# A change to a kernel

A Trainium2 kernel in raw Bass. Each change is traced through the code before it is run; then its result is given, and at the end why.

## The inputs

From the reference program:

~~~python
kernel_name = 'mk_gnn_preln_d4_gnn_r8_6fb394'
~~~

The reference program's inputs, by name, type and shape:

~~~text
x: float32 [6250, 96]
src: int32 [200000]
dst: int32 [200000]
edge_attr_32: float32 [200000, 32]
L0_gnn_W1_l: float32 [96, 96]
L0_gnn_b1: float32 [96]
L0_gnn_W1_r: float32 [96, 96]
L0_gnn_W2_l: float32 [96, 96]
L0_gnn_b2: float32 [96]
L0_gnn_W2_r: float32 [96, 96]
L1_gnn_W_self: float32 [96, 96]
L1_gnn_W_neigh: float32 [96, 96]
L1_gnn_b: float32 [96]
L2_gnn_W1_msg: float32 [96, 96]
L2_gnn_W1_edge: float32 [32, 96]
L2_gnn_W1_root: float32 [96, 96]
L2_gnn_b1: float32 [96]
L2_gnn_W2_msg: float32 [96, 96]
L2_gnn_W2_edge: float32 [32, 96]
L2_gnn_W2_root: float32 [96, 96]
L2_gnn_b2: float32 [96]
L3_gnn_W1: float32 [96, 96]
L3_gnn_b1: float32 [96]
L3_gnn_W2: float32 [96, 96]
L3_gnn_b2: float32 [96]
L3_gnn_gn1_w: float32 [96]
L3_gnn_gn1_b: float32 [96]
L3_gnn_gn1_a: float32 [96]
L3_gnn_gn2_w: float32 [96]
L3_gnn_gn2_b: float32 [96]
L3_gnn_gn2_a: float32 [96]
~~~

## The kernel

This version passes the check below. Parts that the changes do not touch are left out, as marked.

~~~python
from contextlib import ExitStack
import concourse.bass as bass
from concourse import mybir
P = 128
N, E, D, DE = 6250, 200000, 96, 32
TILES = -(-N // P)
NPAD = TILES * P
GROUP = 7
GROUPS = TILES // GROUP
HALF = 16
STEP = 2 * HALF
STEPS = -(-E // (P * STEP))
SLOTS = STEPS * STEP
TAIL = E - (P - 1) * SLOTS
MAIN, REST = 112, 15
QUAD = P // DE
BIG = 3.4028235e38
PAD_NODE = 8191
SRC_BITS = 13
WIN = 8
WINDOWS = NPAD // WIN
ROW = 32
ROWS = P * SLOTS // ROW
WIN_TILES = 3
# ... lines 25 to 30 stand in the diff
A_BUFS = 4
PARTS = 3
EPS = 1e-5
WEIGHTS = ["L0_gnn_W1_l", "L0_gnn_W1_r", "L0_gnn_W2_l", "L0_gnn_W2_r", "L1_gnn_W_self",
           "L1_gnn_W_neigh", "L2_gnn_W1_msg", "L2_gnn_W1_root", "L2_gnn_W2_msg",
           "L2_gnn_W2_root", "L3_gnn_W1", "L3_gnn_W2"]
BIASES = {"L0_gnn_W1_l": "L0_gnn_b1", "L0_gnn_W2_l": "L0_gnn_b2", "L1_gnn_W_self": "L1_gnn_b",
          "L2_gnn_W1_root": "L2_gnn_b1", "L2_gnn_W2_root": "L2_gnn_b2",
          "L3_gnn_W1": "L3_gnn_b1", "L3_gnn_W2": "L3_gnn_b2"}
NORMS = ["L3_gnn_gn1_w", "L3_gnn_gn1_b", "L3_gnn_gn1_a", "L3_gnn_gn2_w", "L3_gnn_gn2_b",
         "L3_gnn_gn2_a"]
STAGES = [
# ... lines 43 to 64 left out
    ("graphnorm", 1, "h2", "x"),
]
def numbered():
    seen = {}
    for i, s in enumerate(STAGES):
# ... lines 70 to 76 stand in the diff
    def __call__(self, ins):
# ... lines 78 to 87 stand in the diff
    return how, sum(s[2] == how for s in PASSES[:k])
def build(nc, a, out):
    f32, bf16, i32, f8 = mybir.dt.float32, mybir.dt.bfloat16, mybir.dt.int32, mybir.dt.float8e4
    ALU = mybir.AluOpType
    ACT = mybir.ActivationFunctionType
    AX = mybir.AxisListType
    with ExitStack() as ctx:
        def sb(name, shape, dt=f32):
            return ctx.enter_context(nc.sbuf_tensor(name, shape, dt))
        def sem(name):
            return ctx.enter_context(nc.semaphore(name))
# ... lines 99 to 105 stand in the diff
        h = sb("h_sb", [P, TILES, D])
        h2 = sb("h2_sb", [P, TILES, D])
        agg = sb("agg_sb", [P, TILES, D])
        tmp = sb("tmp_sb", [P, TILES, D])
        node_tile = {"x": x, "h": h, "h2": h2, "agg": agg, "agg2": tmp}
        src = sb("src_sb", [P, SLOTS + STEP], i32)
        dst_f = sb("dst_f", [P, SLOTS])
        keep = sb("keep", [P, SLOTS])
        idx_stage = sb("idx_stage", [P, 2, HALF], i32)
        keep_stage = sb("keep_stage", [P, 2, HALF])
        edge_buf = sb("edge_buf", [P, 2 * HALF * (2 * D + DE)])
# ... lines 117 to 122 left out
        eaT = sb("eaT", [P, 2, HALF // QUAD, P])
        fix_row = sb("fix_row", [P, D])
        fixed = sb("fixed", [P, D])
# ... lines 126 to 152 stand in the diff
            for v in shape[1:]:
                n *= v
            size = {f32: 4, i32: 4, bf16: 2, f8: 1}[dt]
            assert at * 4 + n * size <= TILES * D * 4 and n * size % 4 == 0
            v = tile[:, :, :].rearrange("p t f -> p (t f)")[0:shape[0], at:at + n * size // 4]
            v = v if dt == f32 else v.bitcast(dt)
            names = "abcd"[:len(shape) - 1]
            if len(names) == 1:
# ... lines 161 to 183 stand in the diff
        stat = sb("stat", [P, 2, TILES])
        prev_i = sb("prev_i", [P, 1], i32)
        col = sb("col", [P, 8])
        first_i = sb("first_i", [P, 1], i32)
        start_i = sb("start_i", [P, 1], i32)
        wide = sb("wide", [P, D])
        crossT = sb("crossT", [D, P])
# ... lines 191 to 199 left out
        ps = ctx.enter_context(nc.psum_tensor("ps", [P, 8, 512], f32))
        ps_nodeT = [ps[0:D, 2 * i:2 * i + 2, :].rearrange("p b (t n) -> p (b t) n", n=P)[:, 0:GROUP, :]
                    for i in range(2)]
        ps_out = ps[:, 4:6, :].rearrange("p b (t n) -> p (b t) n", n=P)[:, 0:GROUP, 0:D]
# ... lines 204 to 233 stand in the diff
        projected = sem("projected")
        drained = sem("drained")
# ... lines 236 to 257 left out
        eaT_ready = [sem(f"eaT_ready{i}") for i in range(2)]
        edge_ready = [sem(f"edge_ready{i}") for i in range(2)]
# ... lines 260 to 265 stand in the diff
        rows_ready = sem("rows_ready")
        win_gathered = [sem(f"win_gathered{i}") for i in range(2)]
        decoded_ready = sem("decoded_ready")
        dec_turned = sem("dec_turned")
        colsT_ready = sem("colsT_ready")
        build_hot = sem("build_hot")
        cells_ready = sem("cells_ready")
        cells_copied = sem("cells_copied")
        block_stored = sem("block_stored")
        stage_free = sem("stage_free")
# ... lines 276 to 281 left out
        a_used = [sem(f"a_used{i}") for i in range(A_BUFS)]
        acc_used = sem("acc_used")
        out_stored = sem("out_stored")
        marks = sem("marks")
        EDGE_PARTS = [(0, MAIN), (MAIN, P - 1), (P - 1, P)]
        def by_tile(v):
# ... lines 288 to 294 stand in the diff
        LAST_N = N - LAST * P
        block = ctx.enter_context(nc.Block())
        @block.sync
        def _(sp):
            def load_edges(to, v, done):
                for p0, p1 in EDGE_PARTS:
                    part = v[p0 * SLOTS:min(p1 * SLOTS, E)]
                    w = part.shape[0] // (p1 - p0)
                    sp.dma_start(to[p0:p1, 0:w], part.rearrange("(p s) -> p s", s=w)).then_inc(done, 16)
            def store_running(r, hf, q, n):
                sp.wait_ge(q["scanned"][hf], r + STEPS * n + 2)
                sp.dma_start(running_rows[:, bass.ds(r * (STEP * D) + hf * HALF * D, HALF * D)],
                             run[:, hf, :, :].rearrange("p s f -> p (s f)")).then_inc(q["stored"][hf], 16)
            def load_attributes(r, hf):
                at = bass.ds(r * (STEP * DE) + hf * HALF * DE, HALF * DE)
                for p0, p1 in EDGE_PARTS:
                    v = a["edge_attr_32"][p0 * SLOTS:p1 * SLOTS, :] if p1 < P else edge_tail
                    sp.dma_start(ea[p0:p1, hf, :, :].rearrange("p s f -> p (s f)"),
                                 v.rearrange("(p s) f -> p (s f)", s=SLOTS)[:, at]).then_inc(ea_loaded[hf], 16)
            sp.sem_inc(stage_free, 1)
            sp.wait_ge(zeroed, 1)
            for i, q in enumerate(sets.values()):
                for hf in range(2):
                    sp.dma_start(running_rows[:, (2 * i + hf) * HALF * D:(2 * i + hf + 1) * HALF * D],
                                 run[:, hf, :, :].rearrange("p s f -> p (s f)")).then_inc(q["stored"][hf], 16)
            load_edges(dst_i, a["dst"], dst_loaded)
# ... lines 321 to 329 stand in the diff
                         ).then_inc(loaded, 16)
            for i, name in enumerate(WEIGHTS):
                sp.dma_start(w_all[0:D, i, :], a[name]).then_inc(loaded, 16)
                if name in BIASES:
                    sp.dma_start(w_all[D:D + 1, i, :], a[BIASES[name]].unsqueeze(0)).then_inc(loaded, 16)
            for i, name in enumerate(("L2_gnn_W1_edge", "L2_gnn_W2_edge")):
                for q in range(QUAD):
# ... lines 337 to 359 stand in the diff
                if stage[0] != "edges":
                    continue
                how, n = place(k)
                q = sets[how]
                if how == "sum":
                    with sp.If(dense):
                        with sp.Fori(0, GROUPS) as r:
                            for b in range(GROUP):
                                uses = len(range(b % A_BUFS, GROUP, A_BUFS))
                                sp.wait_ge(a_used[b % A_BUFS], r * uses + uses * GROUPS * n + b // A_BUFS + 1)
# ... lines 370 to 378 left out
                else:
# ... lines 380 to 383 left out
                    with sp.Fori(0, STEPS - 1) as r:
                        for hf in range(2):
                            store_running(r, hf, q, n)
                            sp.wait_ge(ea_turned[hf], r + STEPS * n + 1)
                            load_attributes(r + 1, hf)
                    for hf in range(2):
                        store_running(STEPS - 1, hf, q, n)
            sp.wait_ge(stage_done, len(STAGES))
            sp.dma_start(by_tile(out[0:LAST * P, :]), x[:, 0:LAST, :]).then_inc(out_stored, 16)
            sp.dma_start(out[LAST * P:N, :], x[0:LAST_N, LAST, :]).then_inc(out_stored, 16)
# ... lines 394 to 422 stand in the diff
                        pool.wait_ge(q["table_stored"], 16 * (n + 1))
                        pool.wait_ge(q["idx_ready"][hf], r + (STEPS + 1) * n + 1)
                        pool.wait_ge(q["scanned"][hf], r + STEPS * n + 1)
                        pool.sem_inc(marks, 1)
                        for s in range(HALF):
                            gather(msg[:, hf, s, :], table, idx_stage[:, hf, s:s + 1], q["gathered"][n][hf])
                for hf in range(2):
                    pool.wait_ge(q["stored"][hf], 16 * STEPS * (n + 1) + 16)
# ... lines 431 to 448 left out
        @block.scalar
        def _(act):
# ... lines 451 to 470 stand in the diff
                if stage[0] in ("norm", "graphnorm"):
                    roots += 1
# ... lines 473 to 475 left out
                elif stage[0] == "project":
                    n = len(stage[1])
                    with act.Fori(0, GROUPS) as r:
                        act.wait_ge(transposed, r + GROUPS * k + 1)
                        for j, (name, _) in enumerate(stage[1]):
                            last = act.copy(node_stage[:, j, :, :],
                                            node_tile[name][:, bass.ds(r * GROUP, GROUP), :])
                        last.then_inc(staged, 1)
                        act.wait_ge(transposed, r + GROUPS * k + 2)
                        act.wait_ge(projected, r + GROUPS * k + 1)
                        for j in range(n):
                            last = act.copy(nodeT[0:D, j, :, :], ps_nodeT[j])
                        last.then_inc(lhs_ready, 1)
                elif stage[0] == "edges" and stage[2] == "max":
                    m = place(k)[1]
                    with act.Fori(0, STEPS) as r:
                        for hf in range(2):
                            act.wait_ge(ea_turned[hf], r + STEPS * m + 1)
                            act.wait_ge(edge_ready[hf], r + STEPS * m + 1)
# ... lines 495 to 539 stand in the diff
            dense = pe.value_load(ok_i[0:1, 0:1], min_val=0, max_val=1)
            def dense_pass(n):
                pe.wait_ge(parts_ready, n + 1)
                with pe.Fori(0, GROUPS) as r:
                    for b in range(GROUP):
# ... lines 545 to 548 left out
                        pe.sem_inc(marks, 1)
                        for t in range(TILES):
                            last = pe.matmul(ps[:, b, 0:PARTS * D], a_buf[:, buf, t, :],
# ... lines 552 to 560 left out
            for i, k, stage in numbered():
# ... lines 562 to 583 left out
                elif stage[0] == "edges":
# ... lines 585 to 590 left out
                    else:
                        with pe.Fori(0, STEPS) as r:
                            for hf in range(2):
# ... lines 594 to 602 left out
                                for g in range(HALF // QUAD):
                                    last = pe.matmul(ps_edge[:, g, :], eaT[:, hf, g, :],
# ... lines 605 to 609 left out
        def _(dve):
# ... lines 611 to 613 left out
            for s in (drained, edge_used, *sets["sum"]["scanned"], *sets["max"]["scanned"]):
                dve.sem_inc(s, 1)
            dve.sem_inc(acc_used, GROUP)
            dve.sem_inc(build_hot, 1)
            def end_stage(ins, i):
                ins.then_inc(stage_done, 1)
                dve.wait_ge(stage_done, i + 1)
            def over_tiles(v):
# ... lines 622 to 630 stand in the diff
            dve.wait_ge(ready, 1)
# ... lines 632 to 645 stand in the diff
            chain(dve.tensor_copy(prev_f, prev_i[:, :]))
            chain(dve.tensor_tensor(join, dst_f[:, 0:1], prev_f, ALU.is_equal))
            chain(dve.tensor_tensor(full, dst_f[:, 0:1], dst_f[:, SLOTS - 1:SLOTS], ALU.is_equal))
            chain(dve.tensor_tensor(cross, join, full, ALU.mult))
            chain(dve.tensor_scalar(scratch, dst_f[:, :], dst_f[:, 0:1], None, ALU.is_equal, ALU.add,
                                    accum_out=first_n))
            chain(dve.tensor_tensor(first_f, start_f, first_n, ALU.add))
# ... lines 653 to 701 stand in the diff
                key = win_keys[:, par, :]
                chain(dve.tensor_scalar(d, key, SRC_BITS, None, ALU.logical_shift_right))
                chain(dve.tensor_scalar(t, key, 7, 63, ALU.logical_shift_right, ALU.bitwise_and))
                if g >= 2:
                    dve.wait_ge(dec_turned, g - 1)
                chain(dve.scalar_tensor_tensor(out=decoded[:, par, 0, :], in0=d, scalar=float(TILES), in1=t,
# ... lines 708 to 735 stand in the diff
            dve.tensor_scalar(ok_i[:, :], ps_bad, 0.0, None, ALU.is_equal).then_inc(ok_ready, 1)
            dve.wait_ge(ok_ready, 1)
# ... lines 738 to 910 left out
~~~

## The check

Each version is built for the chip and then run in the instruction-level simulator with its race detector on. The run must end, and the outputs must be finite and agree with the reference within bounds. A version can fail by a data race, a semaphore race, a deadlock, NaN or inf, wrong values, a read of memory that it has not written, or a refusal by the build. The simulator fills memory that was never written with NaN and refuses most reads of bytes that still belong to an earlier tile.

## Change 1, to the kernel above

~~~diff
--- before.py
+++ after.py
@@ -25,6 +25,7 @@
 WIN_ROWS = WIN_TILES * P // ROW
 WIN_GROUP = 112
 WIN_GROUPS = WINDOWS // WIN_GROUP
+WIN_BLOCKS = TILES // WIN_GROUPS
 QUARTER = 4
 CELLS = WIN * TILES
 MAX_COUNT = 16.0
@@ -70,7 +71,7 @@
         yield i, seen.get(s[0], 0), s
         seen[s[0]] = seen.get(s[0], 0) + 1
 PASSES = [s for s in STAGES if s[0] == "edges"]
-LOADS = 3 + 4 + len(WEIGHTS) + len(BIASES) + 2 * QUAD + len(NORMS)
+LOADS = 2 + len(WEIGHTS) + len(BIASES) + 2 * QUAD + len(NORMS)
 class Chain:
     def __init__(self, engine, sem):
         self.engine, self.sem, self.n, self.reg, self.per = engine, sem, 0, None, 0
@@ -78,10 +79,11 @@
         self.n += 1
         ins.then_inc(self.sem, 1)
         self.engine.wait_ge(self.sem, self.n if self.reg is None else self.reg * self.per + self.n)
-    def enter(self, reg, per):
-        self.reg, self.per, self.at = reg, per, self.n
+    def enter(self, reg, per, first=0):
+        self.reg, self.per, self.at, self.first = reg, per, self.n, first
+        self.n -= first * per
     def leave(self, trips):
-        assert self.n == self.at + self.per
+        assert self.n == self.at + self.per - self.first * self.per
         self.n, self.reg = self.at + self.per * trips, None
 def place(k):
     how = PASSES[k][2]
@@ -99,7 +101,8 @@
         table = nc.dram_tensor("table", (NPAD, D), f32, kind="Internal").ap()
         running = nc.dram_tensor("running", (P * SLOTS, D), f32, kind="Internal").ap()
         keys = nc.dram_tensor("keys", (ROWS, ROW), i32, kind="Internal").ap()
-        starts = nc.dram_tensor("starts", (NPAD + WIN,), i32, kind="Internal").ap()
+        sample_rows = nc.dram_tensor("sample_rows", (P, SLOTS // ROW), f32, kind="Internal").ap()
+        starts = nc.dram_tensor("starts", (NPAD + 1,), f32, kind="Internal").ap()
         adjacency = nc.dram_tensor("adjacency", (TILES, P, TILES * P // 2), bf16, kind="Internal").ap()
         edge_tail = nc.dram_tensor("edge_tail", (SLOTS, DE), f32, kind="Internal").ap()
         x = sb("x_sb", [P, TILES, D])
@@ -126,27 +129,30 @@
         chainT = sb("chainT", [D, P + 1])
         ident = sb("ident", [P, P])
         ones = sb("ones", [P, P])
-        upto = sb("upto", [P, P])
         iota_i = sb("iota_i", [P, P], i32)
         iota_b = sb("iota_b", [P, P], bf16)
-        zeros_b = sb("zeros_b", [P, P], bf16)
         over = sb("over", [P, 4 * TILES])
         neg_max = sb("neg_max", [P, 1])
         bad = sb("bad", [P, 2])
         ok_i = sb("ok_i", [P, 1], i32)
         edges_i = sb("edges_i", [1, 1], i32)
         win_i = sb("win_i", [WIN_GROUP, WIN_GROUPS], i32)
-        start_w = sb("start_w", [WIN_GROUP, WIN_GROUPS], i32)
-        next_w = sb("next_w", [WIN_GROUP, WIN_GROUPS], i32)
-        row_w = sb("row_w", [WIN_GROUP, WIN_GROUPS], i32)
+        v_w = sb("v_w", [WIN_GROUP, WIN_GROUPS])
+        v_n = sb("v_n", [P, TILES])
+        node_i = sb("node_i", [P, TILES], i32)
+        samples = sb("samples", [P, TILES])
+        firsts = sb("firsts", [P, P])
+        find_w = [sb(f"find_w{i}", [WIN_GROUP, WIN_GROUPS]) for i in range(2)]
+        find_n = [sb(f"find_n{i}", [P, TILES]) for i in range(2)]
+        idx_w = sb("idx_w", [WIN_GROUP, WIN_GROUPS], i32)
+        idx_n = sb("idx_n", [P, TILES], i32)
         need_w = sb("need_w", [WIN_GROUP, WIN_GROUPS])
         base_w = sb("base_w", [WIN_GROUP, WIN_GROUPS])
         ramp = sb("ramp", [WIN_GROUP, WIN_GROUPS, WIN_ROWS], i32)
-        row_f = sb("row_f", [WIN_GROUP, WIN_GROUPS])
         ramp_f = sb("ramp_f", [WIN_GROUP, WIN_GROUPS, WIN_ROWS])
         rows_w = sb("rows_w", [WIN_GROUP, WIN_GROUPS, WIN_ROWS], i32)
         cols = sb("cols", [P, 2, WIN_TILES, P // WIN])
-        start_n = sb("start_n", [P, TILES], i32)
+        start_n = sb("start_n", [P, TILES])
         iota_c = sb("iota_c", [P, CELLS], mybir.dt.int16)
         def inside(tile, at, shape, dt):
             n = 1
@@ -161,23 +167,23 @@
                 return v
             return v.rearrange(f"p ({' '.join(names)}) -> p {' '.join(names)}",
                                **{c: m for c, m in zip(names, shape[1:])})
-        dst_lo = inside(h2, 0, [P, SLOTS], bf16)
-        dst_hi = inside(h2, SLOTS // 2, [P, SLOTS], bf16)
-        key_i = inside(h2, SLOTS, [P, SLOTS], i32)
-        lo_hot = inside(agg, 0, [P, 2, HALF, P], bf16)
-        hi_hot = inside(agg, HALF * P, [P, 2, HALF, TILES], bf16)
-        win_keys = inside(h, 0, [WIN_GROUP, 2, WIN_TILES * P], i32)
-        win_tmp = inside(h, 2 * WIN_TILES * P, [WIN_GROUP, 2, WIN_TILES * P], i32)
-        decoded = inside(agg, 0, [WIN_GROUP, 2, 2, WIN_TILES * P], f32)
+        part_i = inside(agg, 0, [P, SLOTS], i32)
+        key_i = inside(h2, 0, [P, SLOTS], i32)
+        near_w = inside(agg, SLOTS, [WIN_GROUP, WIN_GROUPS, P], f32)
+        samples_w = inside(agg, SLOTS + WIN_GROUPS * P, [WIN_GROUP, WIN_GROUPS, SLOTS // ROW], f32)
+        keys_w = inside(agg, 2 * SLOTS, [WIN_GROUP, WIN_GROUPS, ROW], i32)
+        near_n = inside(tmp, SLOTS, [P, TILES, P], bf16)
+        samples_n = inside(x, 0, [P, TILES, SLOTS // ROW], f32)
+        keys_n = inside(x, TILES * TILES, [P, TILES, ROW], i32)
+        a_stage = inside(h, 0, [P, TILES, P], f8)
+        win_keys = inside(h, SLOTS, [WIN_GROUP, 2, WIN_TILES * P], i32)
+        win_tmp = inside(h, SLOTS + 2 * WIN_TILES * P, [WIN_GROUP, 2, WIN_TILES * P], i32)
+        decoded = inside(h, SLOTS + 4 * WIN_TILES * P, [WIN_GROUP, 2, 2, WIN_TILES * P], f32)
         colsT = inside(h2, 0, [P, 2, WIN_TILES, WINDOWS], f32)
         cell_hot = inside(tmp, 0, [P, 2, QUARTER * WIN_TILES, CELLS], bf16)
         low_hot = inside(agg, 0, [P, 2, QUARTER * WIN_TILES, P], bf16)
-        a_stage = inside(h, 0, [P, TILES, P], f8)
         junk = inside(agg, QUARTER * WIN_TILES * P, [P, 2, QUARTER * CELLS], f32)
         count = sb("count", [P, TILES])
-        total = sb("total", [P, TILES])
-        before = sb("before", [P, TILES])
-        end_f = sb("end_f", [P, TILES])
         end_i = sb("end_i", [P, TILES], i32)
         some = sb("some", [P, TILES])
         mean_scale = sb("mean_scale", [P, TILES])
@@ -204,30 +210,26 @@
         ps_outw = ps[:, 4:6, :].rearrange("p b (t n) -> p (b t) n", n=P)
         ps_eaT = [ps[:, i, :].rearrange("p (q n) -> p q n", n=P) for i in range(2)]
         ps_edge = ps[:, 2:6, 0:QUAD * D]
-        ps_dec = ps[:, 0:4, 0:WIN_TILES * WIN_GROUP].rearrange("p (b v) (k n) -> p b v k n", v=2, n=WIN_GROUP)
+        ps_dec = ps[:, 0:2 * WIN_TILES, CELLS:CELLS + WIN_GROUP].rearrange("p (v k) n -> p v k n", v=2)
         ps_cells = ps[:, :, 0:CELLS].rearrange("p (b w) c -> p b w c", b=2)
-        ps_acc = ps[:, 0:2, 0:PARTS * D]
         ps_bad = ps[:, 7, 0:1]
-        ps_count = ps[:, 6, 0:TILES]
-        ps_cum = ps[:, 6, 64:64 + TILES]
-        ps_tot = ps[:, 6, 128:128 + TILES]
+        ps_firsts = ps[:, 6, 0:P]
         ps_lastT = ps[0:D, 7, 0:P]
         ps_carry = ps[:, 7, 128:128 + D]
         ps_stat = ps[:, 7, 256:256 + D]
         stage_done = sem("stage_done")
         dve_done = sem("dve_done")
         loaded = sem("loaded")
+        src_loaded = sem("src_loaded")
+        x_loaded = sem("x_loaded")
+        nodes_found = sem("nodes_found")
         dst_loaded = sem("dst_loaded")
         zeroed = sem("zeroed")
         ready = sem("constants_ready")
         pool_made = sem("pool_made")
-        hot_ready = sem("hot_ready")
-        hot_used = sem("hot_used")
-        count_ready = sem("count_ready")
-        count_copied = sem("count_copied")
-        cum_ready = sem("cum_ready")
         wide_ready = sem("wide_ready")
         wideT_ready = sem("wideT_ready")
+        crossT_copied = sem("crossT_copied")
         staged = sem("staged")
         transposed = sem("transposed")
         lhs_ready = sem("lhs_ready")
@@ -260,6 +262,10 @@
         edge_used = sem("edge_used")
         keys_made = sem("keys_made")
         keys_stored = sem("keys_stored")
+        firsts_wide = sem("firsts_wide")
+        firsts_turned = sem("firsts_turned")
+        find_ready = sem("find_ready")
+        found = [sem(f"found{i}") for i in range(4)]
         starts_made = sem("starts_made")
         starts_stored = sem("starts_stored")
         starts_loaded = sem("starts_loaded")
@@ -288,7 +294,6 @@
             return v.rearrange("(t p) f -> p t f", p=P)
         running_rows = running.rearrange("(p s) f -> p (s f)", p=P)
         dst_i = tmp[:, :, :].bitcast(i32).rearrange("p t f -> p (t f)")[:, 0:SLOTS]
-        part_i = agg[:, :, :].bitcast(i32).rearrange("p t f -> p (t f)")[:, 0:SLOTS]
         scratch = h[:, :, :].rearrange("p t f -> p (t f)")[:, 0:SLOTS]
         valid, prev_f, join, full, cross, first_n, first_f, start_f = (col[:, i:i + 1] for i in range(8))
         LAST = TILES - 1
@@ -321,9 +326,10 @@
             with nc.allow_non_contiguous_dma(reason="one word for each partition"):
                 sp.dma_start(prev_i[1:P, :], a["dst"][SLOTS - 1:(P - 1) * SLOTS:SLOTS].unsqueeze(1)
                              ).then_inc(dst_loaded, 16)
-            load_edges(src, a["src"], loaded)
-            sp.dma_start(x[:, 0:LAST, :], by_tile(a["x"][0:LAST * P, :])).then_inc(loaded, 16)
-            sp.dma_start(x[0:LAST_N, LAST, :], a["x"][LAST * P:N, :]).then_inc(loaded, 16)
+            load_edges(src, a["src"], src_loaded)
+            sp.wait_ge(keys_made, 1)
+            sp.dma_start(keys.rearrange("(p r) c -> p (r c)", p=P), key_i).then_inc(keys_stored, 16)
+            sp.dma_start(sample_rows, samples[:, :]).then_inc(keys_stored, 16)
             sp.dma_start(edge_tail[0:TAIL, :], a["edge_attr_32"][E - TAIL:E, :]).then_inc(loaded, 16)
             sp.dma_start(edge_tail[TAIL:SLOTS, :].rearrange("(p q) f -> p (q f)", p=64),
                          run[0:64, :, :, :].rearrange("p a s f -> p (a s f)")[:, 0:(SLOTS - TAIL) * DE // 64]
@@ -337,23 +343,23 @@
                     sp.dma_start(w_edge[q * DE:(q + 1) * DE, i, q, :], a[name]).then_inc(loaded, 16)
             for i, name in enumerate(NORMS):
                 sp.dma_start(norm_p[:, i, :], a[name].unsqueeze(0).to_broadcast([P, D])).then_inc(loaded, 16)
-            sp.wait_ge(keys_made, 1)
-            sp.dma_start(keys.rearrange("(p r) c -> p (r c)", p=P), key_i).then_inc(keys_stored, 16)
+            def store_blocks(first, end):
+                with sp.Fori(first, end) as r:
+                    sp.wait_ge(cells_copied, r * 4 + 4 + 2)
+                    sp.sem_inc(marks, 1)
+                    sp.dma_start(adjacency[bass.ds(r, 1), :, :].rearrange("a p n -> (a p) n"),
+                                 a_stage.rearrange("p t n -> p (t n)").bitcast(bf16)).then_inc(block_stored, 16)
+                    sp.wait_ge(block_stored, r * 16 + 16)
+                    sp.sem_inc(stage_free, 1)
+            store_blocks(0, 6 * WIN_BLOCKS)
             sp.wait_ge(starts_made, 1)
             with nc.allow_non_contiguous_dma(reason="single words: one for each node"):
-                sp.dma_start(starts[0:NPAD].rearrange("(t p) -> p t", p=P), start_n[:, :]).then_inc(starts_stored, 16)
-                sp.dma_start(starts[NPAD:NPAD + 1].unsqueeze(0), edges_i[:, :]).then_inc(starts_stored, 16)
+                sp.dma_start(starts[1:NPAD + 1].rearrange("(t p) -> p t", p=P), find_n[1][:, :]
+                             ).then_inc(starts_stored, 16)
+                sp.dma_start(starts[0:1].unsqueeze(0), keep[0:1, 0:1]).then_inc(starts_stored, 16)
                 sp.wait_ge(starts_stored, 32)
-                for to, first in ((start_w, 0), (next_w, WIN)):
-                    sp.dma_start(to[:, :], starts[first:first + NPAD].rearrange("(g w e) -> w g e", w=WIN_GROUP, e=WIN)
-                                 [:, :, 0]).then_inc(starts_loaded, 16)
-            with sp.Fori(0, TILES) as r:
-                sp.wait_ge(cells_copied, r * 4 + 4 + 2)
-                sp.sem_inc(marks, 1)
-                sp.dma_start(adjacency[bass.ds(r, 1), :, :].rearrange("a p n -> (a p) n"),
-                             a_stage.rearrange("p t n -> p (t n)").bitcast(bf16)).then_inc(block_stored, 16)
-                sp.wait_ge(block_stored, r * 16 + 16)
-                sp.sem_inc(stage_free, 1)
+                sp.dma_start(start_n[:, :], starts[0:NPAD].rearrange("(t p) -> p t", p=P)).then_inc(starts_loaded, 16)
+            store_blocks(6 * WIN_BLOCKS, TILES)
             sp.wait_ge(ok_ready, 1)
             dense = sp.value_load(ok_i[0:1, 0:1], min_val=0, max_val=1)
             for i, k, stage in numbered():
@@ -394,29 +400,38 @@
             sp.wait_ge(out_stored, 32)
         @block.gpsimd
         def _(pool):
-            pool.memset(ident[:, :], 0.0)
-            pool.memset(upto[:, :], 1.0).then_inc(pool_made, 1)
+            pool.memset(ident[:, :], 0.0).then_inc(pool_made, 1)
             pool.wait_ge(pool_made, 1)
             pool.affine_select(out=ident[:, :], in_=ident[:, :], compare_op=ALU.not_equal, fill=1.0,
                                base=0, pattern=[[-1, P]], channel_multiplier=1)
-            pool.affine_select(out=upto[:, :], in_=upto[:, :], compare_op=ALU.is_ge, fill=0.0,
-                               base=0, pattern=[[1, P]], channel_multiplier=-1)
             pool.iota(iota_i[:, :], pattern=[[1, P]], base=0, channel_multiplier=0)
             pool.iota(iota_c[:, :], pattern=[[1, CELLS]], base=0, channel_multiplier=0)
             pool.iota(win_i[:, :], pattern=[[WIN_GROUP, WIN_GROUPS]], base=0, channel_multiplier=1)
             pool.iota(ramp[:, :, :], pattern=[[0, WIN_GROUPS], [1, WIN_ROWS]], base=0, channel_multiplier=0)
+            pool.iota(node_i[:, :], pattern=[[P, TILES]], base=1, channel_multiplier=1)
             pool.iota(start_i[:, :], pattern=[[0, 1]], base=0, channel_multiplier=SLOTS).then_inc(ready, 1)
             def gather(to, frm, idx, done):
                 pool.indirect_dma_start(to, None, frm, bass.IndirectOffsetOnAxis(ap=idx, axis=0)
                                         ).then_inc(done, 16)
+            pool.wait_ge(keys_stored, 32)
+            for i, (to, frm, idx) in enumerate(((samples_w, sample_rows, idx_w), (keys_w, keys, idx_w))):
+                pool.wait_ge(find_ready, i + 1)
+                for g in range(WIN_GROUPS):
+                    gather(to[:, g, :], frm, idx[:, g:g + 1], found[i])
             pool.wait_ge(rows_ready, 1)
-            pool.wait_ge(keys_stored, 16)
             for g in range(WIN_GROUPS):
                 if g >= 2:
                     pool.wait_ge(decoded_ready, g - 1)
                 for row in range(WIN_ROWS):
                     gather(win_keys[:, g % 2, row * ROW:(row + 1) * ROW], keys, rows_w[:, g, row:row + 1],
                            win_gathered[g % 2])
+            for i, (to, frm) in enumerate(((samples_n, sample_rows), (keys_n, keys))):
+                pool.wait_ge(find_ready, i + 3)
+                for t in range(TILES):
+                    gather(to[:, t, :], frm, idx_n[:, t:t + 1], found[i + 2])
+            pool.wait_ge(nodes_found, 1)
+            pool.dma_start(x[:, 0:LAST, :], by_tile(a["x"][0:LAST * P, :])).then_inc(x_loaded, 16)
+            pool.dma_start(x[0:LAST_N, LAST, :], a["x"][LAST * P:N, :]).then_inc(x_loaded, 16)
             def edge_pass(q, n):
                 with pool.Fori(0, STEPS) as r:
                     for hf in range(2):
@@ -451,20 +466,23 @@
             for s in (lhs_ready, *eaT_ready):
                 act.sem_inc(s, 1)
             act.sem_inc(cells_copied, 2)
+            def copy_keys(g):
+                act.wait_ge(dec_turned, g + 1)
+                act.copy(colsT[:, :, :, g * WIN_GROUP:(g + 1) * WIN_GROUP], ps_dec).then_inc(colsT_ready, 1)
+            copy_keys(0)
             for g in range(WIN_GROUPS):
-                act.wait_ge(dec_turned, g + 1)
-                act.copy(colsT[:, :, :, g * WIN_GROUP:(g + 1) * WIN_GROUP], ps_dec[:, g % 2, :, :, :]
-                         ).then_inc(colsT_ready, 1)
-            with act.Fori(0, TILES) as r:
-                act.wait_ge(stage_free, r + 1)
-                for c in range(4):
-                    cells = ps_cells[:, c % 2, :, :]
-                    act.wait_ge(cells_ready, r * 4 + c + 3)
-                    act.activation(junk[:, c % 2, :].rearrange("p (w c) -> p w c", c=CELLS), cells, ACT.Relu,
-                                   bias=neg_max[:, :], accum_out=over[:, bass.ds(r * 4 + c, 1)])
-                    act.copy(a_stage[:, :, c * 32:(c + 1) * 32].rearrange("p t (w d) -> p w d t", d=WIN),
-                             cells.rearrange("p w (d t) -> p w d t", t=TILES), saturate=False
-                             ).then_inc(cells_copied, 1)
+                if g + 1 < WIN_GROUPS:
+                    copy_keys(g + 1)
+                with act.Fori(g * WIN_BLOCKS, (g + 1) * WIN_BLOCKS) as r:
+                    act.wait_ge(stage_free, r + 1)
+                    for c in range(4):
+                        cells = ps_cells[:, c % 2, :, :]
+                        act.wait_ge(cells_ready, r * 4 + c + 3)
+                        act.activation(junk[:, c % 2, :].rearrange("p (w c) -> p w c", c=CELLS), cells, ACT.Relu,
+                                       bias=neg_max[:, :], accum_out=over[:, bass.ds(r * 4 + c, 1)])
+                        act.copy(a_stage[:, :, c * 32:(c + 1) * 32].rearrange("p t (w d) -> p w d t", d=WIN),
+                                 cells.rearrange("p w (d t) -> p w d t", t=TILES), saturate=False
+                                 ).then_inc(cells_copied, 1)
             roots = 0
             for i, k, stage in numbered():
                 act.wait_ge(stage_done, i)
@@ -495,45 +513,43 @@
                             act.copy(eaT[:, hf, :, :], ps_eaT[hf]).then_inc(eaT_ready[hf], 1)
         @block.tensor
         def _(pe):
-            for s in (transposed, projected, hot_used, *edge_ready, *a_used):
+            for s in (transposed, projected, *edge_ready, *a_used):
                 pe.sem_inc(s, 1)
             pe.sem_inc(cells_ready, 2)
             pe.wait_ge(ready, 1)
             pe.wait_ge(zeroed, 1)
-            pe.matmul(ps_count, zeros_b[:, :], zeros_b[:, 0:TILES], start=True, stop=False)
-            with pe.Fori(0, STEPS) as r:
-                for hf in range(2):
-                    pe.wait_ge(hot_ready, r * 2 + hf + 1)
-                    for s in range(HALF):
-                        last = pe.matmul(ps_count, lo_hot[:, hf, s, :], hi_hot[:, hf, s, :],
-                                         start=False, stop=False)
-                    last.then_inc(hot_used, 1)
-            pe.matmul(ps_count, zeros_b[:, :], zeros_b[:, 0:TILES], start=False, stop=True).then_inc(count_ready, 1)
-            pe.wait_ge(count_copied, 1)
-            pe.matmul(ps_cum, upto[:, :], count[:, :], start=True, stop=True)
-            pe.matmul(ps_tot, ones[:, :], count[:, :], start=True, stop=True).then_inc(cum_ready, 1)
+            pe.wait_ge(firsts_wide, 1)
+            pe.transpose(ps_firsts, firsts[:, :], ident[:, :]).then_inc(firsts_turned, 1)
             pe.wait_ge(wide_ready, 1)
             pe.transpose(ps_lastT, wide[:, :], ident[:, :]).then_inc(wideT_ready, 1)
-            for g in range(WIN_GROUPS):
+            def turn_keys(g):
                 pe.wait_ge(decoded_ready, g + 1)
-                if g >= 2:
-                    pe.wait_ge(colsT_ready, g - 1)
+                if g:
+                    pe.wait_ge(colsT_ready, g)
+                    if g >= 2:
+                        pe.wait_ge(cells_copied, 4 * WIN_BLOCKS * (g - 1) + 2)
+                else:
+                    pe.wait_ge(crossT_copied, 1)
                 for v in range(2):
                     for j in range(WIN_TILES):
-                        last = pe.transpose(ps_dec[:, g % 2, v, j, :], decoded[:, g % 2, v, j * P:(j + 1) * P],
+                        last = pe.transpose(ps_dec[:, v, j, :], decoded[:, g % 2, v, j * P:(j + 1) * P],
                                             ident[0:WIN_GROUP, 0:WIN_GROUP])
                 last.then_inc(dec_turned, 1)
-            pe.wait_ge(colsT_ready, WIN_GROUPS)
-            with pe.Fori(0, TILES) as r:
-                for c in range(4):
-                    pe.wait_ge(build_hot, r * 4 + c + 2)
-                    pe.wait_ge(cells_copied, r * 4 + c + 1)
-                    for w in range(QUARTER):
-                        for j in range(WIN_TILES):
-                            m = j * QUARTER + w
-                            last = pe.matmul(ps_cells[:, c % 2, w, :], low_hot[:, c % 2, m, :],
-                                             cell_hot[:, c % 2, m, :], start=(j == 0), stop=(j == WIN_TILES - 1))
-                    last.then_inc(cells_ready, 1)
+            turn_keys(0)
+            for g in range(WIN_GROUPS):
+                if g + 1 < WIN_GROUPS:
+                    turn_keys(g + 1)
+                pe.wait_ge(colsT_ready, min(g + 2, WIN_GROUPS))
+                with pe.Fori(g * WIN_BLOCKS, (g + 1) * WIN_BLOCKS) as r:
+                    for c in range(4):
+                        pe.wait_ge(build_hot, r * 4 + c + 2)
+                        pe.wait_ge(cells_copied, r * 4 + c + 1)
+                        for w in range(QUARTER):
+                            for j in range(WIN_TILES):
+                                m = j * QUARTER + w
+                                last = pe.matmul(ps_cells[:, c % 2, w, :], low_hot[:, c % 2, m, :],
+                                                 cell_hot[:, c % 2, m, :], start=(j == 0), stop=(j == WIN_TILES - 1))
+                        last.then_inc(cells_ready, 1)
             pe.wait_ge(bad_ready, 1)
             pe.matmul(ps_bad, ones[:, :], bad[:, 0:1], start=True, stop=True).then_inc(bad_summed, 1)
             pe.wait_ge(ok_ready, 1)
@@ -622,9 +638,9 @@
                 return v.unsqueeze(1).to_broadcast([P, TILES, D])
             def over_features(v):
                 return v.unsqueeze(2).to_broadcast([P, TILES, D])
-            for v, value in ((src, 0), (dst_i, PAD_NODE), (prev_i, -1), (zeros_b, 0.0), (ones, 1.0),
+            for v, value in ((src, 0), (dst_i, PAD_NODE), (prev_i, -1), (ones, 1.0),
                              (w_edge, 0.0), (w_all[D:D + 1, :, :], 0.0), (nodeT[D:D + 1, :, :, :], 1.0),
-                             (chainT[:, 0:1], 0.0), (edge_buf, 0.0), (bad, 0.0), (neg_max, -MAX_COUNT), (edges_i, E), (x[:, LAST, :], 0.0), (keep[:, 0:1], 0.0)):
+                             (chainT[:, 0:1], 0.0), (edge_buf, 0.0), (bad, 0.0), (neg_max, -MAX_COUNT), (keep[:, 0:1], 0.0)):
                 last = dve.memset(v if isinstance(v, bass.AP) else v[tuple(slice(None) for _ in v.shape)], value)
             last.then_inc(zeroed, 1)
             dve.wait_ge(zeroed, 1)
@@ -632,14 +648,47 @@
             chain(dve.tensor_copy(iota_b[:, :], iota_i[:, :]))
             dve.wait_ge(dst_loaded, 64)
             chain(dve.tensor_copy(dst_f[:, :], dst_i))
-            dve.wait_ge(loaded, 16 * LOADS)
+            dve.tensor_copy(firsts[:, :], dst_f[:, 0:1].to_broadcast([P, P])).then_inc(firsts_wide, 1)
+            dve.tensor_copy(samples[:, :], dst_f[:, 0:SLOTS:ROW])
+            dve.wait_ge(src_loaded, 48)
             chain(dve.tensor_scalar(part_i, dst_i, SRC_BITS, None, ALU.logical_shift_left))
             dve.tensor_tensor(key_i, part_i, src[:, 0:SLOTS], ALU.bitwise_or).then_inc(keys_made, 1)
-            dve.wait_ge(keys_made, 1)
-            chain(dve.tensor_scalar(part_i, dst_i, 7, None, ALU.arith_shift_right))
-            chain(dve.tensor_copy(dst_hi[:, :], part_i))
-            chain(dve.tensor_scalar(part_i, dst_i, P - 1, None, ALU.bitwise_and))
-            chain(dve.tensor_copy(dst_lo[:, :], part_i))
+            def below(near, table_row, v, rows):
+                shape = [near.shape[0], near.shape[1], near.shape[2]]
+                chain(dve.tensor_tensor(near, table_row, v.unsqueeze(2).to_broadcast(shape), ALU.is_lt))
+                chain(dve.tensor_reduce(rows, near, AX.X, ALU.add))
+            def find_partition(v, near, find):
+                n, g = v.shape[0], v.shape[1]
+                below(near, firsts[0:n, :].unsqueeze(1).to_broadcast([n, g, P]), v, find[0][:, :])
+                chain(dve.tensor_scalar(find[0][:, :], find[0][:, :], -1.0, 0.0, ALU.add, ALU.max))
+            def find_row(v, rows, find, idx):
+                below(rows, rows, v, find[1][:, :])
+                chain(dve.tensor_scalar(find[1][:, :], find[1][:, :], -1.0, 0.0, ALU.add, ALU.max))
+                chain(dve.scalar_tensor_tensor(out=find[0][:, :], in0=find[0][:, :], scalar=float(SLOTS // ROW),
+                                               in1=find[1][:, :], op0=ALU.mult, op1=ALU.add))
+                dve.tensor_copy(idx[:, :], find[0][:, :]).then_inc(find_ready, 1)
+            def count_below(v, rows_i, near, find):
+                chain(dve.tensor_scalar(rows_i, rows_i, SRC_BITS, None, ALU.logical_shift_right))
+                below(near, rows_i, v, find[1][:, :])
+            chain(dve.tensor_scalar(v_w[:, :], win_i[:, :], float(WIN), None, ALU.mult))
+            chain(dve.tensor_copy(v_n[:, :], node_i[:, :]))
+            dve.wait_ge(firsts_turned, 1)
+            chain(dve.tensor_copy(firsts[:, :], ps_firsts))
+            find_partition(v_w[:, :], near_w, find_w)
+            dve.tensor_copy(idx_w[:, :], find_w[0][:, :]).then_inc(find_ready, 1)
+            find_partition(v_n[:, :], near_n, find_n)
+            dve.wait_ge(found[0], 16 * WIN_GROUPS)
+            find_row(v_w[:, :], samples_w, find_w, idx_w)
+            chain(dve.tensor_copy(ramp_f[:, :, :], ramp[:, :, :]))
+            chain(dve.tensor_scalar(base_w[:, :], win_i[:, :], -float(CELLS), None, ALU.mult))
+            dve.wait_ge(found[1], 16 * WIN_GROUPS)
+            count_below(v_w[:, :], keys_w, near_w[:, :, 0:ROW], find_w)
+            chain(dve.tensor_scalar(find_w[1][:, :], find_w[1][:, :], float(ROW), None, ALU.is_ge))
+            chain(dve.tensor_tensor(find_w[0][:, :], find_w[0][:, :], find_w[1][:, :], ALU.add))
+            dve.tensor_tensor(rows_w[:, :, :], ramp_f[:, :, :],
+                              find_w[0][:, :].unsqueeze(2).to_broadcast([WIN_GROUP, WIN_GROUPS, WIN_ROWS]), ALU.add
+                              ).then_inc(rows_ready, 1)
+            dve.tensor_copy(idx_n[:, :], find_n[0][:, :]).then_inc(find_ready, 1)
             chain(dve.tensor_tensor(keep[:, 1:SLOTS], dst_f[:, 1:SLOTS], dst_f[:, 0:SLOTS - 1], ALU.is_equal))
             chain(dve.tensor_copy(start_f, start_i[:, :]))
             chain(dve.tensor_scalar(valid, start_f, float(LAST_N * SLOTS), None, ALU.is_lt))
@@ -653,49 +702,9 @@
             chain(dve.tensor_scalar(first_f, first_f, -1.0, None, ALU.add))
             chain(dve.tensor_copy(first_i[:, :], first_f))
             dve.tensor_copy(wide[:, :], cross.to_broadcast([P, D])).then_inc(wide_ready, 1)
-            with dve.Fori(0, STEPS) as r:
-                for hf in range(2):
-                    at = bass.ds(r * STEP + hf * HALF, HALF)
-                    if hf == 0:
-                        dve.wait_ge(hot_used, r * 2 + 1)
-                    dve.tensor_tensor(lo_hot[:, hf, :, :], iota_b[:, :].unsqueeze(1).to_broadcast([P, HALF, P]),
-                                      dst_lo[:, at].unsqueeze(2).to_broadcast([P, HALF, P]), ALU.is_equal)
-                    dve.tensor_tensor(hi_hot[:, hf, :, :],
-                                      iota_b[:, 0:TILES].unsqueeze(1).to_broadcast([P, HALF, TILES]),
-                                      dst_hi[:, at].unsqueeze(2).to_broadcast([P, HALF, TILES]), ALU.is_equal
-                                      ).then_inc(hot_ready, 1)
-            dve.wait_ge(count_ready, 1)
-            dve.tensor_copy(count[:, :], ps_count).then_inc(count_copied, 1)
-            dve.wait_ge(count_copied, 1)
-            dve.wait_ge(cum_ready, 1)
-            chain(dve.tensor_copy(total[:, :], ps_tot))
-            chain(dve.tensor_tensor_scan(before[:, :], ones[:, 0:TILES], total[:, :], 0.0, ALU.mult, ALU.add))
-            chain(dve.tensor_tensor(before[:, :], before[:, :], total[:, :], ALU.subtract))
-            chain(dve.tensor_tensor(end_f[:, :], before[:, :], ps_cum, ALU.add))
-            chain(dve.tensor_scalar(end_f[:, :], end_f[:, :], -1.0, 0.0, ALU.add, ALU.max))
-            chain(dve.tensor_copy(end_i[:, :], end_f[:, :]))
-            chain(dve.tensor_scalar(some[:, :], count[:, :], 0.0, None, ALU.is_gt))
-            chain(dve.tensor_scalar(mean_scale[:, :], count[:, :], 1.0, None, ALU.max))
-            chain(dve.reciprocal(mean_scale[:, :], mean_scale[:, :]))
-            chain(dve.tensor_tensor(mean_scale[:, :], mean_scale[:, :], some[:, :], ALU.mult))
             dve.wait_ge(wideT_ready, 1)
-            chain(dve.tensor_copy(crossT[:, :], ps_lastT))
-            chain(dve.tensor_tensor(before[:, :], before[:, :], ps_cum, ALU.add))
-            chain(dve.tensor_tensor(before[:, :], before[:, :], count[:, :], ALU.subtract))
-            dve.tensor_copy(start_n[:, :], before[:, :]).then_inc(starts_made, 1)
-            dve.wait_ge(starts_loaded, 32)
-            chain(dve.tensor_scalar(row_w[:, :], start_w[:, :], 5, None, ALU.arith_shift_right))
-            chain(dve.tensor_copy(row_f[:, :], row_w[:, :]))
-            chain(dve.tensor_copy(ramp_f[:, :, :], ramp[:, :, :]))
-            dve.tensor_tensor(rows_w[:, :, :], ramp_f[:, :, :],
-                              row_f[:, :].unsqueeze(2).to_broadcast([WIN_GROUP, WIN_GROUPS, WIN_ROWS]), ALU.add
-                              ).then_inc(rows_ready, 1)
-            chain(dve.scalar_tensor_tensor(out=need_w[:, :], in0=row_w[:, :], scalar=-float(ROW), in1=next_w[:, :],
-                                           op0=ALU.mult, op1=ALU.add))
-            chain(dve.tensor_scalar(need_w[:, :], need_w[:, :], float(WIN_TILES * P), None, ALU.is_gt))
-            chain(dve.tensor_reduce(bad[0:WIN_GROUP, 0:1], need_w[:, :], AX.X, ALU.max))
-            chain(dve.tensor_scalar(base_w[:, :], win_i[:, :], -float(CELLS), None, ALU.mult))
-            for g in range(WIN_GROUPS):
+            dve.tensor_copy(crossT[:, :], ps_lastT).then_inc(crossT_copied, 1)
+            def decode(g):
                 par = g % 2
                 d, t = win_tmp[:, 0, :], win_tmp[:, 1, :]
                 dve.wait_ge(win_gathered[par], 16 * WIN_ROWS * (g // 2 + 1))
@@ -708,28 +717,55 @@
                                                op0=ALU.mult, op1=ALU.add))
                 chain(dve.tensor_scalar(decoded[:, par, 0, :], decoded[:, par, 0, :], base_w[:, g:g + 1], None,
                                         ALU.add))
+                chain(dve.tensor_scalar(need_w[:, g:g + 1], decoded[:, par, 0, WIN_TILES * P - 1:WIN_TILES * P],
+                                        float(CELLS), None, ALU.is_lt))
                 chain(dve.tensor_scalar(d, key, P - 1, None, ALU.bitwise_and))
                 dve.tensor_copy(decoded[:, par, 1, :], d).then_inc(decoded_ready, 1)
                 dve.wait_ge(decoded_ready, g + 1)
-            dve.wait_ge(colsT_ready, WIN_GROUPS)
-            with dve.Fori(0, TILES) as r:
-                chain.enter(r, 1)
-                dve.wait_ge(build_hot, r * 4 + 1)
-                chain(dve.tensor_copy(cols[:, :, :, :], colsT[:, :, :, bass.ds(r * (P // WIN), P // WIN)]))
-                for c in range(4):
-                    dve.wait_ge(cells_ready, r * 4 + c + 1)
-                    for j in range(WIN_TILES):
-                        for w in range(QUARTER):
-                            dve.tensor_scalar(cell_hot[:, c % 2, j * QUARTER + w, :], iota_c[:, :],
-                                              cols[:, 0, j, c * QUARTER + w:c * QUARTER + w + 1], None, ALU.is_equal)
-                    dve.tensor_tensor(
-                        low_hot[:, c % 2, :, :].rearrange("p (j w) n -> p j w n", w=QUARTER),
-                        iota_b[:, :].unsqueeze(1).unsqueeze(1).to_broadcast([P, WIN_TILES, QUARTER, P]),
-                        cols[:, 1, :, c * QUARTER:(c + 1) * QUARTER].unsqueeze(3)
-                        .to_broadcast([P, WIN_TILES, QUARTER, P]), ALU.is_equal).then_inc(build_hot, 1)
-                chain.leave(TILES)
+            decode(0)
+            for g in range(WIN_GROUPS):
+                if g + 1 < WIN_GROUPS:
+                    decode(g + 1)
+                dve.wait_ge(colsT_ready, g + 1)
+                with dve.Fori(g * WIN_BLOCKS, (g + 1) * WIN_BLOCKS) as r:
+                    chain.enter(r, 1, g * WIN_BLOCKS)
+                    dve.wait_ge(build_hot, r * 4 + 1)
+                    chain(dve.tensor_copy(cols[:, :, :, :], colsT[:, :, :, bass.ds(r * (P // WIN), P // WIN)]))
+                    for c in range(4):
+                        dve.wait_ge(cells_ready, r * 4 + c + 1)
+                        for j in range(WIN_TILES):
+                            for w in range(QUARTER):
+                                dve.tensor_scalar(cell_hot[:, c % 2, j * QUARTER + w, :], iota_c[:, :],
+                                                  cols[:, 0, j, c * QUARTER + w:c * QUARTER + w + 1], None, ALU.is_equal)
+                        dve.tensor_tensor(
+                            low_hot[:, c % 2, :, :].rearrange("p (j w) n -> p j w n", w=QUARTER),
+                            iota_b[:, :].unsqueeze(1).unsqueeze(1).to_broadcast([P, WIN_TILES, QUARTER, P]),
+                            cols[:, 1, :, c * QUARTER:(c + 1) * QUARTER].unsqueeze(3)
+                            .to_broadcast([P, WIN_TILES, QUARTER, P]), ALU.is_equal).then_inc(build_hot, 1)
+                    chain.leave(WIN_BLOCKS)
+                if g == 4:
+                    dve.wait_ge(found[2], 16 * TILES)
+                    find_row(v_n[:, :], samples_n, find_n, idx_n)
+                if g == 5:
+                    dve.wait_ge(found[3], 16 * TILES)
+                    count_below(v_n[:, :], keys_n, samples_n[:, :, 0:ROW], find_n)
+                    dve.scalar_tensor_tensor(out=find_n[1][:, :], in0=find_n[0][:, :], scalar=float(ROW),
+                                             in1=find_n[1][:, :], op0=ALU.mult, op1=ALU.add).then_inc(starts_made, 1)
+                    dve.wait_ge(starts_made, 1)
+                    dve.memset(x[:, LAST, :], 0.0).then_inc(nodes_found, 1)
+                    chain(dve.tensor_scalar(find_n[0][:, :], find_n[1][:, :], -1.0, 0.0, ALU.add, ALU.max))
+                    chain(dve.tensor_copy(end_i[:, :], find_n[0][:, :]))
+            dve.wait_ge(starts_loaded, 16)
+            chain(dve.tensor_tensor(count[:, :], find_n[1][:, :], start_n[:, :], ALU.subtract))
+            chain(dve.tensor_scalar(some[:, :], count[:, :], 0.0, None, ALU.is_gt))
+            chain(dve.tensor_scalar(mean_scale[:, :], count[:, :], 1.0, None, ALU.max))
+            chain(dve.reciprocal(mean_scale[:, :], mean_scale[:, :]))
+            chain(dve.tensor_tensor(mean_scale[:, :], mean_scale[:, :], some[:, :], ALU.mult))
+            dve.wait_ge(loaded, 16 * LOADS)
+            dve.wait_ge(x_loaded, 32)
             dve.wait_ge(cells_copied, 4 * TILES + 2)
             dve.wait_ge(block_stored, 16 * TILES)
+            chain(dve.tensor_reduce(bad[0:WIN_GROUP, 0:1], need_w[:, :], AX.X, ALU.max))
             chain(dve.tensor_reduce(bad[:, 1:2], over[:, :], AX.X, ALU.max))
             dve.tensor_tensor(bad[:, 0:1], bad[:, 0:1], bad[:, 1:2], ALU.max).then_inc(bad_ready, 1)
             dve.wait_ge(bad_summed, 1)
~~~

### Trace

**Step 1. Hunks in order.**
- `WIN_BLOCKS = TILES // WIN_GROUPS`; `LOADS` loses five; `Chain.enter` gains `first`.
- DRAM: adds `sample_rows`; `starts` becomes f32 with NPAD+1 words.
- SBUF: `upto`, `zeros_b`, `start_w`, `next_w` and others go; `v_w`, `v_n`, `node_i`, `firsts`, `samples`, `find_w`, `find_n`, `idx_w`, `idx_n` come.
- Aliases inside `x`, `h`, `h2`, `agg`, `tmp` are redrawn.
- PSUM: `ps_dec` moves to banks 0-5, columns 392-503; `ps_firsts` is in bank 6.
- Semaphores: five go, eleven come.
- sync: keys stored early, block stores split at 42, starts exchanged between.
- gpsimd: search gathers, then the `x` load.
- scalar, tensor, vector: key turning interleaved with seven block loops; counting by search replaces counting by matmul.

**Step 2. Constants.** TILES=49, SLOTS=1568, SLOTS//ROW=49, WINDOWS=784, WIN_GROUPS=7, WIN_BLOCKS=7, CELLS=392. Seven loops of seven blocks cover 49. `loaded` now has edge_tail and its padding (2), weights, biases, 2*QUAD and norms, which equals the new `LOADS`. Source gives 3*16=48 on `src_loaded`; `x` gives 32 on `x_loaded`.

**Step 3. Does Chain still count right?** Let n0 be the count at entry of loop 0. Inside, n=n0+1 and the wait is r+n0+1; `leave(7)` gives n0+7. If loop 1 starts at M, n becomes M-7, then M-6, and at r=7 the wait is M+1. The assertion is M-6 == M+1-7. At r=48 in loop 6, with M'=entry, the wait is 48+M'-42+1=M'+7. Correct, also with the extra chained calls between loops.

**Step 4. Aliases in words of 4704.**
- `h`: a_stage 0-1568, win_keys to 2336, win_tmp to 3104, decoded to 4640. All disjoint, as they must be now that they live together. `scratch` shares only a_stage's words and is written before any block.
- `agg`: part_i 0-1568, near_w to 2464, samples_w to 2807, keys_w 3136-3360. low_hot 0-1536 and junk 1536-4672 come after `rows_ready`; ACT's junk write follows `cells_ready`, which follows DVE's `build_hot`.
- `tmp`: near_n 1568 to exactly 4704, so the assertion `<=` holds. cell_hot comes later on DVE.
- `x`: samples_n to 2401, keys_n to 3969; the LAST tile starts at 4608.
- `h2`: key_i is overwritten by colsT. ACT's first write follows dec_turned, decoded, gathered keys, and Pool's `wait_ge(keys_stored, 32)`.

**Step 5. Is the search right?** `firsts` holds dst_f[:,0] spread over columns; after the transpose every partition holds all 128 first nodes. For value v, the partition is count(first<v)-1, floored at 0; the sample row likewise. `idx = part*49+row` indexes `keys` with ROWS=6272. Then row*32+count is the number of edges below v. For `node_i` with base 1, v=node+1, so this is the node's end. For v=0, partition 0, row 0, count 0. For v=6272, the pad 8191 begins in row 6250; the row found is 6249, count 32, result 200000=E. The window path adds one when count is 32, giving row 6250, and 6250+11=6261 is within 6271.

**Step 6. Starts.** `starts[1:NPAD+1]` receives the ends and `starts[0:1]` receives keep[0,0], memset to 0; the visible write touches only keep[:,1:]. The load waits `starts_stored` 32, and `count` waits `starts_loaded` 16. All sides are f32, so the HWDGE does not cast. The old `end_i` value, end-1 floored at zero, is reproduced.

**Step 7. Operand legality.** near_n is bf16 but holds 0 or 1, and its reduction writes f32 `find_n[0]`. `tensor_tensor(near, rows_i, v, is_lt)` mixes int32 and f32 inputs. The VectorE section of the Trainium skill says compute is fp32 with integer operands converted, exact below 2^24; node numbers fit. Only one input of any new operation is in PSUM.

**Step 8. The overflow test.** decoded is (dst-8w)*49+tile. The last slot below 392 means slot 383 still belongs to the window, so the window needs at least 384 slots. The former test was above 384; at exactly 384 the general path is taken, which gives the same sums. All seven `need_w` columns are written before the reduction.

**Step 9. Can `ps_dec` collide with `ps_cells`?** They share banks 0-5, and the Trainium skill's PSUM section makes two engines in one bank and quadrant an error. `turn_keys(G)` for G>=2 waits cells_copied 28(G-1)+2. At G=2, loop 0 has made 28 copies over the initial 2, so 30 is exact. At G=6 it needs 142=5*28+2. Conversely loop g waits colsT_ready min(g+2,7), so ACT's read of group g+1 is over before any cell matmul. Group 1 waits colsT_ready 1. In bank 7, `turn_keys(0)` waits `crossT_copied`. The DVE read of bank 6 is chained before `wide_ready`. No cell accumulation is open when transposes clear bits.

**Step 10. colsT shared by ACT and DVE.** While DVE loop g reads columns 16r to 16r+15, that is 112g to 112g+111, ACT may write 112(g+1) onward. The bytes are disjoint although the spans interleave. DVE waits colsT_ready g+1.

**Step 11. Progress.** `find_ready` runs 1 (idx_w), 2 (row), 3 (idx_n), 4 (after loop 4); Pool waits 1, 2, then 3, 4. Pool's group 6 needs decoded_ready 5, made before loop 3, so samples_n is fetched before DVE waits `found[2]`. After block 41, SP has given stage_free 43; ACT can run block 42. SP then needs `starts_made`, which DVE makes after loop 5 and `found[3]`, with no need of block 42. Then SP stores block 42. No cycle. Of the loads, SP's early `keys_made` wait needs only dst and src, both issued before it.

**Step 12. Reuse of indices and same-engine reads.** idx_w is rewritten after found[0]=112; idx_n after found[2]=784. win_keys is refetched after decoded_ready g-1. crossT has no own wait on DVE, but the colsT_ready wait carries it through PE's `crossT_copied`. `samples` is written before the in-order operation that increments `keys_made`.

**Step 13. The late `x` load.** Is anything reading `x` before it lands? Pool waits `nodes_found`, on a memset issued after the chained searches finished. DVE waits x_loaded 32 before bad_ready, and PE and SP wait ok_ready. ACT waits only stage_done 0 at stage 0. If that stage were a projection of `x`, ACT could copy early; the stage list is left out. The kernel name says pre-norm, and a norm starts on DVE. This stays a residual doubt, not a printed fault.

**Step 14. Space.** New tiles add 1800 bytes and removed ones 1468, so the sizes grow by 332 bytes per partition; the total cannot be formed. Semaphores grow by six.

**Step 15. Forecast.** No printed fault was found. The riskiest new access is PE's transpose into banks that ACT drains, closed by `pe.wait_ge(cells_copied, 4 * WIN_BLOCKS * (g - 1) + 2)`. The remaining risk is the hidden first stage and hidden uses of removed names. A pass is expected.

Verdict before the run: it passes the check (chance of passing: 82 in 100).

### Result

The version passed the check.

## Why change 1 passed

A near version failed with a data race:

~~~text
PsumBankConflict: PSUM bank conflict (core 0): PE WRITE(ps) and the earlier Activation READ(ps) both use PSUM bank 0, partitions 0-31, and nothing orders them: the earlier instruction is Activation instruction #2 and engine PE is only synchronized with Activation instructions through #1.
Prior Instruction I-3337 : ACT TensorCopy wait:S[dec_turned]>=2 out=[dt.float32@h2_sb_set+112:[[4704, 128], [784, 6], [1, 112]]] in=[dt.float32@ps_set+392:[[4096, 128], [512, 6], [1, 112]]]  update:S[colsT_ready]++1
[cut]
~~~

From that version to this one:

~~~diff
--- before.py
+++ after.py
@@ -352,5 +352,5 @@
                     sp.wait_ge(block_stored, r * 16 + 16)
                     sp.sem_inc(stage_free, 1)
-            store_blocks(0, 5 * WIN_BLOCKS)
+            store_blocks(0, 6 * WIN_BLOCKS)
             sp.wait_ge(starts_made, 1)
             with nc.allow_non_contiguous_dma(reason="single words: one for each node"):
@@ -360,5 +360,5 @@
                 sp.wait_ge(starts_stored, 32)
                 sp.dma_start(start_n[:, :], starts[0:NPAD].rearrange("(t p) -> p t", p=P)).then_inc(starts_loaded, 16)
-            store_blocks(5 * WIN_BLOCKS, TILES)
+            store_blocks(6 * WIN_BLOCKS, TILES)
             sp.wait_ge(ok_ready, 1)
             dense = sp.value_load(ok_i[0:1, 0:1], min_val=0, max_val=1)
@@ -527,4 +527,6 @@
                 if g:
                     pe.wait_ge(colsT_ready, g)
+                    if g >= 2:
+                        pe.wait_ge(cells_copied, 4 * WIN_BLOCKS * (g - 1) + 2)
                 else:
                     pe.wait_ge(crossT_copied, 1)
@@ -538,4 +540,5 @@
                 if g + 1 < WIN_GROUPS:
                     turn_keys(g + 1)
+                pe.wait_ge(colsT_ready, min(g + 2, WIN_GROUPS))
                 with pe.Fori(g * WIN_BLOCKS, (g + 1) * WIN_BLOCKS) as r:
                     for c in range(4):
@@ -741,8 +744,8 @@
                             .to_broadcast([P, WIN_TILES, QUARTER, P]), ALU.is_equal).then_inc(build_hot, 1)
                     chain.leave(WIN_BLOCKS)
-                if g == 2:
+                if g == 4:
                     dve.wait_ge(found[2], 16 * TILES)
                     find_row(v_n[:, :], samples_n, find_n, idx_n)
-                if g == 3:
+                if g == 5:
                     dve.wait_ge(found[3], 16 * TILES)
                     count_below(v_n[:, :], keys_n, samples_n[:, :, 0:ROW], find_n)
~~~

Keys and cells shared PSUM banks before too, but now their phases are interleaved. `ps_dec` takes columns 392 to 503 of banks 0 to 5, beside `ps_cells` in columns 0 to 391, and PE writes both while ACT drains both. Disjoint columns do not help. The message reports a conflict by bank and partitions, and the Trainium skill's PSUM page says two engines in one bank and quadrant at once collide.

In the near version PE had no wait between `turn_keys(1)` and loop 0. The named ACT read waits `dec_turned` >= 2 and writes h2 at offset 112, so it is the copy of group 1. PE was synchronized with ACT only through #1, the copy of group 0, by `pe.wait_ge(colsT_ready, g)` at g = 1. The unnamed PE write is likely loop 0's first cell matmul. Its `cells_copied` wait of 1 is met by the initial increment of 2, and the `build_hot` wait reaches ACT only through `colsT_ready` 1.

`pe.wait_ge(colsT_ready, min(g + 2, WIN_GROUPS))` now demands 2 before loop 0.

The reverse order, transposes of group G over cells that ACT still reads, is closed by `pe.wait_ge(cells_copied, 4 * WIN_BLOCKS * (g - 1) + 2)`, which asks for 30 at G = 2 and 142 at G = 6. Removing that line alone was not run. The old kernel finished all key copies before any cell matmul.

On a chip. No chip run of this version is shown, and a pass in the simulator leaves that open.

The trace in hindsight. The forecast was right. Step 9 decided it: it derived both directions of the bank sharing, including "loop g waits colsT_ready min(g+2,7)", the wait whose absence the near run exposes. Step 15 ranked the `cells_copied` guard as riskiest; the near message instead concerns the `colsT_ready` one. Recounted: 30 and 142 in step 9, the `stage_free` value 43 in step 11, and 1800 against 1468 bytes in step 14. The pass settles, for the simulator, step 13's doubt about an early read of `x` (the stage list is left out), step 14's unformed space total and step 15's doubt about hidden uses of removed names.

To carry over. When two phases that used to run one after the other are interleaved over shared PSUM banks, check both directions: where the two share a bank and quadrant, the new writer needs a wait that covers another engine's last read of the other phase's data, whatever columns each uses, and initial semaphore increments must not satisfy it early.
